# A change to a kernel

A Trainium2 kernel in raw Bass. Each change is traced through the code before it is run; then its result is given, and at the end why.

## The inputs

From the reference program:

~~~python
kernel_name = 'mk_conv_attn_hybrid_d2_conv_nchw384_r2_b8c695'
~~~

The reference program's inputs, by name, type and shape:

~~~text
x: float32 [8, 192, 32, 32]
L0_conv_q_w: float32 [192, 192]
L0_conv_q_gamma: float32 [192]
L0_conv_q_beta: float32 [192]
L0_conv_q_mean: float32 [192]
L0_conv_q_var: float32 [192]
L0_conv_k_w: float32 [192, 192]
L0_conv_k_gamma: float32 [192]
L0_conv_k_beta: float32 [192]
L0_conv_k_mean: float32 [192]
L0_conv_k_var: float32 [192]
L0_conv_v_w: float32 [192, 192]
L0_conv_v_gamma: float32 [192]
L0_conv_v_beta: float32 [192]
L0_conv_v_mean: float32 [192]
L0_conv_v_var: float32 [192]
L0_conv_p_w: float32 [192, 192]
L0_conv_p_gamma: float32 [192]
L0_conv_p_beta: float32 [192]
L0_conv_p_mean: float32 [192]
L0_conv_p_var: float32 [192]
L1_attn_Wq: float32 [192, 192]
L1_attn_Wk: float32 [192, 192]
L1_attn_Wv: float32 [192, 192]
L1_attn_Wo: float32 [192, 192]
L1_attn_bo: float32 [192]
L1_ffn_gate_w: float32 [192, 4]
L1_ffn_gate_b: float32 [4]
L1_ffn_w1: float32 [4, 192, 768]
L1_ffn_b1: float32 [4, 768]
L1_ffn_w2: float32 [4, 768, 192]
L1_ffn_b2: float32 [4, 192]
~~~

## The kernel

This version passes the check below. Parts that the changes do not touch are left out, as marked.

~~~python
from contextlib import ExitStack
import numpy as np
import concourse.bass as bass
from concourse import mybir
F32 = mybir.dt.float32
F16 = mybir.dt.float16
BF16 = mybir.dt.bfloat16
ALU = mybir.AluOpType
ACT = mybir.ActivationFunctionType
AX = mybir.AxisListType
B, C, N = 8, 192, 1024
P = 128
CC = C // 2
NT = N // P
QB = 512
NB = N // QB
TB = QB // P
TAIL = C - P
GROUPS = 32
SPIKE_HEADS = 8
HEADS, D = 6, C // 6
PAIRS = HEADS // 2
EXPERTS, HID = 4, 4 * C
HC = HID // P
CHUNKS = EXPERTS * HC
QK_PARTS = 3
COL_QK, COL_V = 0, 2 * C
COL_GATE = 3 * C
COL_W1 = COL_GATE + EXPERTS
IN_COLS = COL_W1 + EXPERTS * HID
OUT_CHUNKS = CHUNKS + 2
W_SCALE = 2.0 ** 6
U_SCALE = 2.0 ** 8
A_SCALE = 2.0 ** 4
P_SCALE = 2.0 ** 10
M_SCALE = 2.0 ** 8
SPIKE_SCALE = W_SCALE * 4
MAGIC = 1.5 * 2.0 ** 23
MASKED = -1.0e30
P_SHIFT = float(A_SCALE * A_SCALE * np.sqrt(D) * np.log(P_SCALE))
SPIKE_ATTN = float(np.float32((C // SPIKE_HEADS) ** -0.5 * 2)) / 64
K_ID, K_MKQ, K_MQK, K_GRP, K_BLK = 0, P, 2 * P, 3 * P, 3 * P + CC
K_ROW, K_TIE = 3 * P + 2 * CC, 3 * P + 2 * CC + 1
K_COLS = K_TIE + EXPERTS * EXPERTS
FRONT_STEPS, TAIL_STEPS = 53, 33
M_ITEMS = [(b, t, half, pair) for b in range(NB) for t in range(b * TB, (b + 1) * TB)
           for half in range(b + 1) for pair in range(PAIRS)]
E_ITEMS = [(b, pair, kc) for b in range(NB) for pair in range(PAIRS) for kc in range((b + 1) * TB)]
NM, NE = len(M_ITEMS), len(E_ITEMS)
PV_LAG = 2
HALVES = (slice(0, P // 2), slice(P // 2, P))
F_LAG = 3
N_P32, N_H = 5, 4
N_FILLS = 12
TAIL_AT = ({"wo": 20, "residual": 20, "norm": 24, "turn": 27, "high": 28, "low": 28, "scores": 31,
# ... lines 56 to 58 left out
FRONT_AT = {"stats": 3, "sums": 4.5, "sums2": 5.5, "variance": 5.5, "clip": 6, "xs": 8.5,
# ... lines 60 to 62 left out
PIECE_AT = (10, 12, 14, 16, 18, 20, 21.5)
PER_CHUNK = 2.75
NORM_PARTS = 3
NORM_STEPS = 4
PV_BANK = (0, 1, 0, 1, 0, 1)
H_BANK = (0, 6) + tuple(i % 2 for i in range(2, NB * CHUNKS))
def maximum_step(i):
    return FRONT_AT["maxima"] + int(2 * i / PER_CHUNK) / 2
class Aside:
    def __init__(self, part):
        self.part = part
        self.due = next(part, None)
    def until(self, step):
        while self.due is not None and self.due <= step:
            self.due = next(self.part, None)
    def finish(self):
        while self.due is not None:
            self.due = next(self.part, None)
class Count:
    def __init__(self):
        self.n = 0
    def more(self, n):
        self.n += n
        return self.n
def run_ends():
    return [j for j, (b, pair, kc) in enumerate(E_ITEMS) if kc == (b + 1) * TB - 1]
def build(nc, x_ch, x_tok, consts, w_conv, bn_rows, bn_q, w_in, w_out, b1, b2, gate_b, out):
    with ExitStack() as ctx:
        def sb(name, shape, dt):
            return ctx.enter_context(nc.sbuf_tensor(name, shape, dt))
        per_image = {}
        def sem(name, gain=0):
            handle = ctx.enter_context(nc.semaphore(name))
            per_image[handle.name] = gain
            return handle
        def at(s, img, n):
            return img * per_image[s.name] + n
        def whole(s):
            return per_image[s.name]
        kst = sb("kst", [P, K_COLS], F32)
# ... lines 103 to 106 left out
        ident = kst[:, K_ID:K_ID + P]
        group = kst[0:CC, K_GRP:K_GRP + CC]
        block_diag = kst[0:CC, K_BLK:K_BLK + CC]
        NCV = 4 * C
        wc_h = sb("wc_h", [CC + 1, 2, NCV], F16)
        wc_l = sb("wc_l", [CC + 1, 2, NCV], F16)
        q_sb = sb("q_sb", [CC, 2, 2], F32)
# ... lines 114 to 121 left out
        xc = sb("xc", [CC, 2, N], F32)
        xt = sb("xt", [P, NT, C], F32)
        tmp = sb("tmp", [P, NT * 2 * C], F32)
        xs = sb("xs", [CC + 1, 2, N], F16)
# ... lines 126 to 136 left out
        qk_all = sb("qk_all", [P, 2 * QK_PARTS * N], F16)
# ... lines 138 to 140 left out
        ROWS = ((0, 0), (0, 1), (1, 0))
        v32 = sb("v32", [P, NT * PAIRS, 3 * D], F32)
        v32_heads = v32[:, :, :].rearrange("p g (a d) -> p g a d", a=3)
        room32 = sb("room32", [P, 3 * 2 * QB], F32)
# ... lines 145 to 171 left out
            def __init__(self, name, tiles):
                self.stats = sb(name + "_stats", [P, tiles, 6], F32)
                self.sums = sb(name + "_sums", [P, 3, tiles], F32)
                self.mean = sb(name + "_mean", [P, tiles], F32)
                self.var = sb(name + "_var", [P, tiles], F32)
                self.pow = sb(name + "_pow", [P, tiles], F32)
                self.tmp = sb(name + "_tmp", [P, tiles], F32)
                self.rstd = sb(name + "_rstd", [P, tiles], F32)
# ... lines 180 to 183 left out
        m16 = sb("m16", [P, NT, HEADS, 2], F16)
        mrow = sb("mrow", [2 * HEADS, N], F16)
        gsc = sb("gsc", [P, TB, EXPERTS], F32)
        gex = sb("gex", [P, TB, EXPERTS], F32)
        gpr = sb("gpr", [P, TB, EXPERTS], F32)
        gt1 = sb("gt1", [P, TB], F32)
        gt2 = sb("gt2", [P, TB], F32)
        gcmp = sb("gcmp", [P, TB, EXPERTS, EXPERTS], F32)
        gcm2 = sb("gcm2", [P, TB, EXPERTS, EXPERTS], F32)
        gcnt = sb("gcnt", [P, TB, EXPERTS], F32)
        gate = sb("gate", [P, NT, EXPERTS], F32)
        b2_ones = sb("b2_ones", [P, P], F16)
        bn_st = qk_all[0:CC + 1, 0:24 * C].bitcast(F32).rearrange("p (k c) -> p k c", k=4)
        bn_t = room32[0:CC + 1, 0:9 * C].rearrange("p (k c) -> p k c", k=3)
        bq_st = sb("bq_st", [CC, 2, 4], F32)
        bq_t = sb("bq_t", [CC, 4, 2], F32)
        wc = u[0:CC + 1, :, :].rearrange("p t c -> p (t c)")[:, 0:2 * NCV].rearrange("p (c n) -> p c n", c=2)
        acc_flat = acc[:, :, :].rearrange("p t c -> p (t c)")
        b2_st = acc_flat[0:2, 0:4 * C]
        b2_t = acc_flat[0:2, 4 * C:6 * C].bitcast(F16)
        ps = ctx.enter_context(nc.psum_tensor("ps", [P, 8, QB], F32))
        small_in = sem("small_in")
        rows_in = sem("rows_in")
        late_in = sem("late_in")
        stage_in = [sem("stage_in0"), sem("stage_in1")]
        stage_hi = sem("stage_hi")
        stage_lo = sem("stage_lo")
        setup_dve = sem("setup_dve")
        setup_pool = sem("setup_pool")
        setup_act = sem("setup_act")
        consts_ready = sem("consts_ready")
        b2_ready = sem("b2_ready")
        x_ch_in = sem("x_ch_in", 16)
        x_tok_in = sem("x_tok_in", 16)
        front_step = sem("front_step", FRONT_STEPS)
        gn_rhs = sem("gn_rhs", 2)
        gn_ps = sem("gn_ps", 2)
        var_ready = sem("var_ready", 2)
        pow_done = sem("pow_done", 2)
        gn_ready = sem("gn_ready", 1)
        x_relu = sem("x_relu", 2)
        xs_ready = sem("xs_ready", 2)
        q_ps = sem("q_ps", 2 * NB)
# ... lines 227 to 273 left out
        h_ps = sem("h_ps", NB * CHUNKS)
        h_act = sem("h_act", NB * CHUNKS)
        h_hi = sem("h_hi", NB * CHUNKS)
        h_lo = sem("h_lo", NB * CHUNKS)
        f2_done = sem("f2_done", NB * CHUNKS)
        y_used = sem("y_used", NB * EXPERTS)
        stored = sem("stored", 16 * NB)
        W = 2048
        pieces = [(kind, c0, min(W, IN_COLS - c0)) for kind in ("head", "tail")
                  for c0 in range(0, IN_COLS, W)]
        FLAT = OUT_CHUNKS * C
        pieces += [("out", c0, min(W, FLAT - c0)) for c0 in range(0, FLAT, W)]
        n_small, n_rows, n_late = 2, 3, 3
        wout_h_flat = wout_h[:, :, :].rearrange("p k c -> p (k c)")
        wout_l_flat = wout_l[:, :, :].rearrange("p k c -> p (k c)")
        block = ctx.enter_context(nc.Block())
        @block.sync
        def _(sp):
            def load(img):
                sp.wait_ge(xs_ready, at(xs_ready, img, 0))
                sp.dma_start(xc[:, :, :], x_ch[img]).then_inc(x_ch_in, 16)
                sp.wait_ge(t1_ready, at(t1_ready, img, 0))
                sp.dma_start(xt[:, :, :], x_tok[img]).then_inc(x_tok_in, 16)
            def spread(img):
                for b in range(NB):
                    tok = slice(b * QB, (b + 1) * QB)
                    sp.wait_ge(qk_hi, at(qk_hi, img, QK_PARTS * (b + 1)))
                    sp.wait_ge(qk_lo, at(qk_lo, img, QK_PARTS * (b + 1)))
                    for r in range(4):
                        row = slice(D * r, D * r + D)
                        for n, (q, k) in enumerate(ROWS):
                            dst = slice(D * n, D * n + D)
                            if r < 2:
                                sp.dma_start(q4[dst, r:HEADS:4, tok], qk[row, q, 0:3:2, tok])\
                                  .then_inc(heads_in[b], 16)
                            else:
                                sp.dma_start(q4[dst, r, tok], qk[row, q, 0, tok]).then_inc(heads_in[b], 16)
                for b in range(NB):
                    sp.wait_ge(mrow_done, at(mrow_done, img, b + 1))
                    for h in range(HEADS):
                        sp.dma_start(q4[3 * D:3 * D + 2, h, b * QB:(b + 1) * QB],
                                     mrow[2 * h:2 * h + 2, b * QB:(b + 1) * QB])\
                          .then_inc(mrow_in[b], 16)
            sp.dma_start(kst[:, :], consts).then_inc(small_in, 16)
            sp.dma_start(xc[:, :, :], x_ch[0]).then_inc(x_ch_in, 16)
            sp.dma_start(wc[0:CC, :, :], w_conv).then_inc(small_in, 16)
            for n, (kind, c0, w) in enumerate(pieces):
                if n >= 2:
                    sp.wait_ge(stage_lo, n - 1)
                src = {"head": w_in[0], "tail": w_in[1], "out": w_out}[kind][:, c0:c0 + w]
                sp.dma_start(stage[:, n % 2, 0:w], src).then_inc(stage_in[n % 2], 16)
            for img in range(B - 1):
                spread(img)
                load(img + 1)
            spread(B - 1)
        @block.tensor
        def _(pe):
            def project(dst, high, low, cols, tok, tokens_stationary):
                for n, (w, a, c) in enumerate(((win_h, high, 0), (win_l, high, 0), (win_h, low, 0),
                                               (win_t, high, 1), (win_t, low, 1))):
                    lhs, rhs = w[:, cols], a[:, c, tok]
                    if tokens_stationary:
                        lhs, rhs = rhs, lhs
                    mm = pe.matmul(dst, lhs, rhs, start=(n == 0), stop=(n == 4))
                return mm
            def transpose_block(b, bank):
                for t in range(TB):
                    for c in range(2):
                        mm = pe.transpose(ps[:, bank + c, t * P:(t + 1) * P],
                                          u[:, b * TB + t, c * P:(c + 1) * P], ident)
                return mm
            def maximum_rows(img, b, bank):
                pe.wait_ge(m_split, at(m_split, img, b + 1))
                for t in range(TB):
                    mm = pe.matmul(ps[0:2 * HEADS, bank, t * P:(t + 1) * P],
                                   m16[:, b * TB + t, :, :].rearrange("p h two -> p (h two)"),
                                   ident16[:, :], start=True, stop=True)
                mm.then_inc(mrow_ps, 1)
# ... lines 352 to 372 left out
            def front(img, later):
# ... lines 374 to 438 left out
                for i in range(QK_PARTS * NB):
# ... lines 440 to 444 left out
                    project(ps[:, 4 + i % 4, :], ah, al, slice(COL_QK + j * P, COL_QK + (j + 1) * P),
                            slice(b * QB, (b + 1) * QB), False).then_inc(qk_ps, 1)
                for t in range(NT):
                    if t % 4 == 0:
# ... lines 449 to 487 left out
            def tail(img, b, later):
# ... lines 489 to 494 left out
                A, BB = CHUNKS, CHUNKS + 1
# ... lines 496 to 547 left out
            def experts(img, following):
# ... lines 549 to 585 left out
                for i in range(NB * CHUNKS + F_LAG):
                    if i < NB * CHUNKS:
                        hidden(i)
                    following.until(i - 0.5)
                    if i >= F_LAG and (i - F_LAG) % HC == 0:
                        aside.until(i)
                        following.until(i)
                    if i >= F_LAG:
                        expert_out(i - F_LAG)
                    aside.until(i)
                    following.until(i)
                following.finish()
            first = Aside(front(0, False))
            first.until(FRONT_AT["sums2"])
            pe.wait_ge(consts_ready, 1)
            first.until(FRONT_AT["turn"])
            pe.wait_ge(stage_lo, len(pieces))
            first.finish()
            pe.wait_ge(b2_ready, 1)
            attend(0, False)
            for img in range(B - 1):
                experts(img, Aside(front(img + 1, True)))
                attend(img + 1, True)
            experts(B - 1, Aside(iter(())))
        @block.scalar
        def _(act):
            def rows_of_maxima(img, b, bank):
                act.wait_ge(mrow_ps, at(mrow_ps, img, b + 1))
                act.activation(mrow[:, b * QB:(b + 1) * QB], ps[0:2 * HEADS, bank, :], ACT.Copy)\
                   .then_inc(mrow_done, 1)
            def front(img, later):
                yield FRONT_AT["xs"] - 1
                act.wait_ge(gn_ready, at(gn_ready, img, 1))
                if later:
                    act.wait_ge(o_lo, at(o_lo, img, 0))
                tx = tmp[0:CC, 0:2 * N].rearrange("p (c n) -> p c n", c=2)
                for c in range(2):
                    yield FRONT_AT["xs"] - 1 + c
                    act.activation(tx[:, c, :], xc[:, c, :], ACT.Relu, scale=g_rstd[:, c:c + 1],
                                   bias=gn_b[:, c:c + 1]).then_inc(x_relu, 1)
                for i in range(2 * NB):
                    b, m = divmod(i, 2)
                    if m == 0:
                        yield FRONT_AT["q"] + 2 * b
                    act.wait_ge(q_ps, at(q_ps, img, i + 1))
                    act.activation(tx[:, m, b * QB:(b + 1) * QB], ps[0:CC, 6 - 2 * b + m, :], ACT.Relu,
                                   scale=q_sb[:, m, 0:1], bias=q_sb[:, m, 1:2]).then_inc(q_relu, 1)
                for t in range(NT):
                    if t % 2 == 0:
                        yield FRONT_AT["kv"] + t // 2
                    if t == 0:
                        act.wait_ge(q_int, at(q_int, img, NB))
                    act.wait_ge(kv_ps, at(kv_ps, img, t + 1))
                    act.activation(tmp[:, t * 2 * C:(t + 1) * 2 * C], ps[:, 4 + (t + 2) % 4, 0:2 * C],
                                   ACT.Relu, scale=1 / SPIKE_SCALE).then_inc(kv_relu, 1)
                for b in range(NB):
                    yield FRONT_AT["high"] + b
                    act.wait_ge(a_tr, at(a_tr, img, b + 1))
                    act.activation(ah[:, :, b * QB:(b + 1) * QB], ps[:, 4 + 2 * b:6 + 2 * b, :],
                                   ACT.Copy, scale=U_SCALE).then_inc(ah_done, 1)
                for i in range(QK_PARTS * NB):
                    b, j = divmod(i, QK_PARTS)
                    yield FRONT_AT["qk"] + (i + 1) // 2
                    act.wait_ge(qk_ps, at(qk_ps, img, i + 1))
                    act.activation(qk[:, 0, j, b * QB:(b + 1) * QB], ps[:, 4 + i % 4, :], ACT.Copy,
                                   scale=A_SCALE / (U_SCALE * W_SCALE)).then_inc(qk_hi, 1)
                for t in range(0, NT, 2):
                    if t % 4 == 0:
                        yield FRONT_AT["v"] + t // 4
                    if t == 0:
                        if later:
                            act.wait_ge(pv_done, at(pv_done, img, 0))
                    act.wait_ge(v_ps, at(v_ps, img, t // 2 + 1))
                    act.activation(v32_heads[:, t * PAIRS:(t + 2) * PAIRS, 0:3:2, :],
                                   ps[:, 4 + t // 2, 0:2 * C].rearrange("p (g a d) -> p g a d", a=2, d=D),
                                   ACT.Copy,
                                   scale=A_SCALE / (U_SCALE * W_SCALE)).then_inc(v_hi, 1)
                yield maximum_step(NM // 2 - 1)
                rows_of_maxima(img, 0, 4)
            def high_of_output(img, run):
                b, pair = divmod(run, PAIRS)
                act.wait_ge(o_done, at(o_done, img, run + 1))
                rows = slice(2 * D * (pair % 2), 2 * D * (pair % 2) + 2 * D)
                act.activation(o_h[rows, pair // 2, b * QB:(b + 1) * QB],
                               o32[rows, pair // 2, b * QB:(b + 1) * QB], ACT.Copy)\
                   .then_inc(o_hi, 1)
            def store(img, b):
                act.wait_ge(y_used, at(y_used, img, (b + 1) * EXPERTS))
                act.dma_start(out[img, :, b * TB:(b + 1) * TB, :], acc[:, b * TB:(b + 1) * TB, :])\
                   .then_inc(stored, 16)
# ... lines 676 to 713 left out
            def experts(img, following):
                aside = Aside(tail(img, 1))
                for i in range(NB * CHUNKS):
# ... lines 717 to 722 left out
                    act.activation(h32[:, i % N_H, :], ps[:, H_BANK[i], :], ACT.Gelu,
                                   scale=1 / (U_SCALE * W_SCALE), bias=b1_sb[:, n:n + 1])\
                       .then_inc(h_act, 1)
                    if i >= N_H:
                        act.wait_ge(f2_done, at(f2_done, img, i - N_H + 1))
                    act.wait_ge(h_act, at(h_act, img, i + 1))
                    act.activation(h_h[:, i % N_H, :], h32[:, i % N_H, :], ACT.Copy, scale=A_SCALE)\
                       .then_inc(h_hi, 1)
                    aside.until(i)
                    following.until(i)
                    if i == CHUNKS + 4:
                        store(img, 0)
                following.finish()
            for b in range(2):
                rows = slice(b * CC, CC + b)
                act.dma_start(bn_st[rows, :, :], bn_rows[rows]).then_inc(rows_in, 16)
            act.dma_start(bq_st[:, :, :], bn_q).then_inc(rows_in, 16)
            act.dma_start(xt[:, :, :], x_tok[0]).then_inc(x_tok_in, 16)
            for dst, src in ((b1_sb[:, :], b1), (b2_st[:, :], b2), (gb_sb[:, :, :], gate_b)):
                act.dma_start(dst, src).then_inc(late_in, 16)
            act.wait_ge(setup_dve, 2)
            act.activation(bn_t[:, 1, :], bn_t[:, 0, :], ACT.Sqrt).then_inc(setup_act, 1)
            act.activation(bq_t[:, 1, :], bq_t[:, 0, :], ACT.Sqrt).then_inc(setup_act, 1)
            first = Aside(front(0, False))
            for n, (kind, c0, w) in enumerate(pieces):
                act.wait_ge(stage_in[n % 2], 16 * (n // 2 + 1))
                src = stage[:, n % 2, 0:w]
                dst = {"head": win_h, "tail": win_t, "out": wout_h_flat}[kind][:, c0:c0 + w]
                act.activation(dst, src, ACT.Copy, scale=W_SCALE).then_inc(stage_hi, 1)
                if n:
                    first.until(PIECE_AT[n])
            act.wait_ge(late_in, 16 * n_late)
            first.finish()
            attend(0)
            for img in range(B - 1):
# ... lines 758 to 763 left out
        def _(pool):
# ... lines 765 to 770 left out
            for n, (dst, value) in enumerate(fills):
                nc.gpsimd.memset(dst, value).then_inc(setup_pool, 1)
                pool.wait_ge(setup_pool, n + 1)
            def group_power(img):
                pool.wait_ge(var_ready, at(var_ready, img, 1))
                nc.gpsimd.tensor_tensor(g_st[1][:, :], g_st[0][:, :], minus_half[0:CC, 0:2], ALU.pow)\
                  .then_inc(pow_done, 1)
# ... lines 778 to 791 left out
            def attend(img):
# ... lines 793 to 796 left out
                def low_of_output(run):
                    b, pair = divmod(run, PAIRS)
                    if run:
                        pool.wait_ge(o_lo, at(o_lo, img, run))
                    pool.wait_ge(o_hi, at(o_hi, img, run + 1))
                    rows = slice(2 * D * (pair % 2), 2 * D * (pair % 2) + 2 * D)
                    where = (rows, pair // 2, slice(b * QB, (b + 1) * QB))
                    nc.gpsimd.tensor_tensor(o_l[where], o32[where], o_h[where], ALU.subtract).then_inc(o_lo, 1)
                def power_of_tail(b):
                    pool.wait_ge(var2_ready, at(var2_ready, img, b + 1))
                    nc.gpsimd.tensor_tensor(norm2.pow[:, :], norm2.var[:, :], minus_half[:, 0:TB], ALU.pow)\
                      .then_inc(pow2_done, 1)
# ... lines 809 to 814 left out
            def gate_exp_of_block_1(img):
                pool.wait_ge(gate_sub, at(gate_sub, img, 2))
                nc.gpsimd.tensor_tensor(gex[:, :, :], euler[:, :, :], gsc[:, :, :], ALU.pow)\
                  .then_inc(gate_exp, 1)
# ... lines 819 to 826 left out
        def _(dve):
            V = nc.vector
            def norm_statistics(norm, img, src, tiles, step, steps, signal):
                for n, t in enumerate(tiles):
                    V.bn_stats(norm.stats[:, n, :], src[:, t, :]).then_inc(step, 1)
                dve.wait_ge(step, at(step, img, steps.more(len(tiles))))
                even, odd = norm.stats[:, :, 0:3], norm.stats[:, :, 3:6]
                V.tensor_tensor(norm.sums[:, 0, :], even[:, :, 1], odd[:, :, 1], ALU.add).then_inc(step, 1)
                V.tensor_tensor(norm.sums[:, 1, :], even[:, :, 1], odd[:, :, 1], ALU.subtract).then_inc(step, 1)
                V.tensor_tensor(norm.sums[:, 2, :], even[:, :, 2], odd[:, :, 2], ALU.add).then_inc(step, 1)
                dve.wait_ge(step, at(step, img, steps.more(3)))
                V.tensor_scalar(norm.mean[:, :], norm.sums[:, 0, :], 1 / 2, None, ALU.mult).then_inc(step, 1)
                V.scalar_tensor_tensor(out=norm.sums[:, 1, :], in0=norm.sums[:, 1, :], scalar=1 / 4,
                                       in1=norm.sums[:, 1, :], op0=ALU.mult, op1=ALU.mult).then_inc(step, 1)
                V.tensor_scalar(norm.sums[:, 2, :], norm.sums[:, 2, :], 1 / C, 1e-5, ALU.mult, ALU.add)\
                 .then_inc(step, 1)
# ... lines 843 to 845 left out
            def refine(img, v, y, a, rstd, step, steps):
                V.tensor_tensor(a, y, y, ALU.mult).then_inc(step, 1)
                dve.wait_ge(step, at(step, img, steps.more(1)))
                V.scalar_tensor_tensor(out=a, in0=a, scalar=-0.5, in1=v, op0=ALU.mult, op1=ALU.mult).then_inc(step, 1)
                dve.wait_ge(step, at(step, img, steps.more(1)))
                V.scalar_tensor_tensor(out=rstd, in0=a, scalar=1.5, in1=y, op0=ALU.add, op1=ALU.mult).then_inc(step, 1)
                dve.wait_ge(step, at(step, img, steps.more(1)))
            def normalized_block(norm, img, src, b, tiles, step, steps, signal):
                for n, t in zip(tiles, range(b * TB, (b + 1) * TB)):
                    V.tensor_scalar(u[:, t, 0:C], src[:, t, :], norm.mean[:, n:n + 1],
                                    norm.rstd[:, n:n + 1], ALU.subtract, ALU.mult).then_inc(step, 1)
                dve.wait_ge(step, at(step, img, steps.more(TB)))
                V.tensor_copy(u[:, b * TB:(b + 1) * TB, C:], u[:, b * TB:(b + 1) * TB, P:C])\
                 .then_inc(signal, 1)
            def front(img, later):
                steps = Count()
                yield FRONT_AT["stats"]
                dve.wait_ge(x_ch_in, at(x_ch_in, img, 16))
                for c in range(2):
                    for s in range(2):
                        V.bn_stats(gn_st[:, c, s, :], xc[:, c, s * 512:(s + 1) * 512]).then_inc(front_step, 1)
                dve.wait_ge(front_step, at(front_step, img, steps.more(4)))
                part = gn_st[:, :, :, :].rearrange("p c s (o k) -> p c (s o) k", o=2)
                V.tensor_reduce(gn_s[:, :], part[:, :, :, 1], AX.X, ALU.add).then_inc(gn_rhs, 1)
                yield FRONT_AT["sums"]
                dve.wait_ge(gn_ps, at(gn_ps, img, 1))
                V.tensor_scalar(gn_m[:, :], ps[0:CC, 7, 0:2], 1 / 4, None, ALU.mult).then_inc(front_step, 1)
                dve.wait_ge(front_step, at(front_step, img, steps.more(1)))
                V.tensor_tensor(gn_d[:, :, :], part[:, :, :, 1],
                                gn_m[:, :, None].broadcast_to([CC, 2, 4]), ALU.subtract).then_inc(front_step, 1)
                dve.wait_ge(front_step, at(front_step, img, steps.more(1)))
                V.tensor_tensor(gn_d[:, :, :], gn_d[:, :, :], gn_d[:, :, :], ALU.mult).then_inc(front_step, 1)
                dve.wait_ge(front_step, at(front_step, img, steps.more(1)))
                V.scalar_tensor_tensor(out=gn_d[:, :, :], in0=part[:, :, :, 2], scalar=4 / N,
                                       in1=gn_d[:, :, :], op0=ALU.mult, op1=ALU.add).then_inc(front_step, 1)
                dve.wait_ge(front_step, at(front_step, img, steps.more(1)))
                V.tensor_reduce(gn_v[:, :], gn_d[:, :, :], AX.X, ALU.add).then_inc(gn_rhs, 1)
                yield FRONT_AT["variance"]
                dve.wait_ge(gn_ps, at(gn_ps, img, 2))
# ... lines 885 to 892 left out
                def spike(dst, t, signal):
                    V.tensor_scalar(t, t, 4.0, MAGIC, ALU.min, ALU.add).then_inc(front_step, 1)
                    dve.wait_ge(front_step, at(front_step, img, steps.more(1)))
                    V.tensor_scalar(dst, t, MAGIC, None, ALU.subtract).then_inc(signal, 1)
                for c in range(2):
                    yield FRONT_AT["xs"] + c
# ... lines 899 to 914 left out
                V.tensor_tensor(kv32[:, :, :], ps[0:CC, 4, 0:C].rearrange("p (m e) -> p m e", m=2),
                                block_diag[:, None, :].broadcast_to([CC, 2, CC]), ALU.mult).then_inc(front_step, 1)
                dve.wait_ge(front_step, at(front_step, img, steps.more(1)))
                V.tensor_copy(kv_h[:, :, :], kv32[:, :, :]).then_inc(front_step, 1)
# ... lines 919 to 921 left out
                for b in range(NB):
# ... lines 923 to 927 left out
                    V.tensor_scalar(ai[0:CC, :, b * QB:(b + 1) * QB], tx[:, :, b * QB:(b + 1) * QB],
                                    MAGIC, MAGIC, ALU.add, ALU.subtract).then_inc(a_int, 1)
                for i in range(NT // 2):
                    if i % 2 == 0:
# ... lines 932 to 952 left out
                for b in range(NB):
                    yield FRONT_AT["low"] + b
                    dve.wait_ge(ah_done, at(ah_done, img, b + 1))
                    V.scalar_tensor_tensor(out=al[:, :, b * QB:(b + 1) * QB],
                                           in0=ps[:, 4 + 2 * b:6 + 2 * b, :], scalar=U_SCALE,
                                           in1=ah[:, :, b * QB:(b + 1) * QB], op0=ALU.mult,
                                           op1=ALU.subtract).then_inc(al_done, 1)
                for i in range(QK_PARTS * NB):
                    b, j = divmod(i, QK_PARTS)
# ... lines 962 to 964 left out
                    V.scalar_tensor_tensor(out=qk[:, 1, j, tok], in0=ps[:, 4 + i % 4, :],
                                           scalar=A_SCALE / (U_SCALE * W_SCALE), in1=qk[:, 0, j, tok],
                                           op0=ALU.mult, op1=ALU.subtract).then_inc(qk_lo, 1)
                for i, (b, t, half, pair) in enumerate(M_ITEMS):
                    yield maximum_step(i)
# ... lines 970 to 975 left out
                    if i + 1 in (NM // 3, NM):
# ... lines 977 to 982 left out
                        V.tensor_scalar(mx[:, 0, rows, :], mx[:, 0, rows, :], P_SHIFT, -1 / M_SCALE,
                                        ALU.subtract, ALU.mult).then_inc(front_step, 1)
                        dve.wait_ge(front_step, at(front_step, img, steps.more(1)))
                        V.tensor_copy(m16[:, rows, :, 0], mx[:, 0, rows, :]).then_inc(front_step, 1)
                        dve.wait_ge(front_step, at(front_step, img, steps.more(1)))
                        V.tensor_tensor(m16[:, rows, :, 1], mx[:, 0, rows, :], m16[:, rows, :, 0],
                                        ALU.subtract).then_inc(m_split, 1)
                assert steps.n == FRONT_STEPS, steps.n
            def tail(img, b, later):
# ... lines 992 to 997 left out
                for i in range(2):
                    n = b * TB + 2 * i
                    dve.wait_ge(wo_ps, at(wo_ps, img, 2 * b + i + 1))
                    V.scalar_tensor_tensor(
                        out=acc[:, n:n + 2, :],
                        in0=ps[:, bank + i, 0:2 * C].rearrange("p (t c) -> p t c", t=2),
                        scalar=1 / (A_SCALE * W_SCALE), in1=t1[:, n:n + 2, :],
                        op0=ALU.mult, op1=ALU.add).then_inc(tail_step, 1)
                dve.wait_ge(tail_step, at(tail_step, img, steps.more(2)))
                norm_statistics(norm2, img, acc, range(b * TB, (b + 1) * TB), tail_step, steps, var2_ready)
# ... lines 1008 to 1014 left out
                V.scalar_tensor_tensor(out=ul[:, :, b * QB:(b + 1) * QB],
                                       in0=ps[:, bank:bank + 2, :], scalar=U_SCALE,
                                       in1=uh[:, :, b * QB:(b + 1) * QB], op0=ALU.mult,
                                       op1=ALU.subtract).then_inc(ul_done, 1)
                yield when["gate"]
                tiles = slice(b * TB, (b + 1) * TB)
# ... lines 1021 to 1032 left out
                dve.wait_ge(gate_exp, at(gate_exp, img, b + 1))
                V.tensor_reduce(gt1[:, :], gex[:, :, :], AX.X, ALU.add).then_inc(tail_step, 1)
                dve.wait_ge(tail_step, at(tail_step, img, steps.more(1)))
                V.reciprocal(gt2[:, :], gt1[:, :]).then_inc(tail_step, 1)
                dve.wait_ge(tail_step, at(tail_step, img, steps.more(1)))
                V.tensor_tensor(gpr[:, :, :], gex[:, :, :], gt2[:, :, None].broadcast_to(each), ALU.mult)\
# ... lines 1039 to 1051 left out
                dve.wait_ge(tail_step, at(tail_step, img, steps.more(2)))
                V.tensor_tensor(gcmp[:, :, :, :], gcmp[:, :, :, :], gcm2[:, :, :, :], ALU.add).then_inc(tail_step, 1)
                dve.wait_ge(tail_step, at(tail_step, img, steps.more(1)))
                V.tensor_reduce(gcnt[:, :, :], gcmp[:, :, :, :], AX.X, ALU.add).then_inc(tail_step, 1)
                dve.wait_ge(tail_step, at(tail_step, img, steps.more(1)))
                V.scalar_tensor_tensor(out=gpr[:, :, :], in0=gcnt[:, :, :], scalar=2.0,
                                       in1=gpr[:, :, :], op0=ALU.is_lt, op1=ALU.mult).then_inc(tail_step, 1)
                dve.wait_ge(tail_step, at(tail_step, img, steps.more(1)))
                V.tensor_reduce(gt1[:, :], gpr[:, :, :], AX.X, ALU.add).then_inc(tail_step, 1)
                dve.wait_ge(tail_step, at(tail_step, img, steps.more(1)))
                V.tensor_scalar(gt1[:, :], gt1[:, :], 1e-9, None, ALU.add).then_inc(tail_step, 1)
                dve.wait_ge(tail_step, at(tail_step, img, steps.more(1)))
                V.reciprocal(gt2[:, :], gt1[:, :]).then_inc(tail_step, 1)
                dve.wait_ge(tail_step, at(tail_step, img, steps.more(1)))
                V.scalar_tensor_tensor(out=gate[:, tiles, :], in0=gpr[:, :, :],
# ... lines 1067 to 1071 left out
            def attend(img, later):
                def normalize(run, part):
# ... lines 1074 to 1079 left out
                    elif part == 1:
# ... lines 1081 to 1086 left out
                        V.transpose(rden.rearrange("p (k j) -> p k j", j=D),
                                    rcp[:, :, None].broadcast_to([P, QB // D, D])).then_inc(rden_ready, 1)
                    else:
                        dve.wait_ge(rden_ready, at(rden_ready, img, done + 4))
# ... lines 1091 to 1108 left out
            def experts(img, following):
                def add_expert(y):
                    b, e = divmod(y, EXPERTS)
                    dve.wait_ge(f2_done, at(f2_done, img, (y + 1) * HC))
                    for t in range(TB):
                        n = b * TB + t
                        if y and t == 0:
                            dve.wait_ge(y_used, at(y_used, img, y))
                        ins = V.scalar_tensor_tensor(
                            out=acc[:, n, :], in0=ps[:, 2 + t // 2, (t % 2) * C:(t % 2 + 1) * C],
                            scalar=gate[:, n, e:e + 1], in1=acc[:, n, :], op0=ALU.mult, op1=ALU.add)
                    ins.then_inc(y_used, 1)
                aside = Aside(tail(img, 1, True))
                for i in range(NB * CHUNKS + F_LAG):
# ... lines 1123 to 1125 left out
                    if i < NB * CHUNKS:
# ... lines 1127 to 1130 left out
                        V.scalar_tensor_tensor(out=h_l[:, s, :], in0=h32[:, s, :], scalar=A_SCALE,
                                               in1=h_h[:, s, :], op0=ALU.mult, op1=ALU.subtract)\
                         .then_inc(h_lo, 1)
                    aside.until(i)
                    following.until(i)
                following.finish()
            setup = Count()
            def step(ins):
                ins.then_inc(setup_dve, 1)
                dve.wait_ge(setup_dve, setup.more(1))
            def newton(y, v, a, into):
                step(V.tensor_tensor(a, y, y, ALU.mult))
                step(V.scalar_tensor_tensor(out=a, in0=a, scalar=-0.5, in1=v, op0=ALU.mult, op1=ALU.mult))
                step(V.scalar_tensor_tensor(out=into, in0=a, scalar=1.5, in1=y, op0=ALU.add, op1=ALU.mult))
            first = Aside(front(0, False))
            dve.wait_ge(rows_in, 16 * n_rows)
            step(V.tensor_scalar(bn_t[:, 0, :], bn_st[:, 3, :], 1e-5, None, ALU.add))
            step(V.tensor_scalar(bq_t[:, 0, :], bq_st[:, :, 3], 1e-5, None, ALU.add))
            dve.wait_ge(small_in, 16 * n_small)
            first.until(FRONT_AT["stats"])
            step(V.tensor_copy(ident16[:, :], ident))
            step(V.tensor_copy(identb[:, :], ident))
            step(V.tensor_scalar(mask_kq[:, :], kst[:, K_MKQ:K_MKQ + P], MASKED, None, ALU.mult))
            step(V.tensor_scalar(mask_qk[:, :], kst[:, K_MQK:K_MQK + P], MASKED, None, ALU.mult))
            first.until(FRONT_AT["sums"])
            dve.wait_ge(setup_act, 2)
            step(V.reciprocal(bn_t[:, 1, :], bn_t[:, 1, :]))
            first.until(FRONT_AT["variance"])
            newton(bn_t[:, 1, :], bn_t[:, 0, :], bn_t[:, 2, :], bn_t[:, 1, :])
            first.until(FRONT_AT["clip"])
            step(V.reciprocal(bq_t[:, 1, :], bq_t[:, 1, :]))
            newton(bq_t[:, 1, :], bq_t[:, 0, :], bq_t[:, 2, :], bq_t[:, 1, :])
            step(V.tensor_tensor(bq_t[:, 2, :], bq_t[:, 1, :], bq_st[:, :, 0], ALU.mult))
            step(V.tensor_tensor(bq_t[:, 3, :], bq_t[:, 2, :], bq_st[:, :, 2], ALU.mult))
            step(V.tensor_tensor(q_sb[:, :, 1], bq_st[:, :, 1], bq_t[:, 3, :], ALU.subtract))
            step(V.tensor_scalar(q_sb[:, :, 0], bq_t[:, 2, :], 1 / SPIKE_SCALE, None, ALU.mult))
            step(V.tensor_tensor(bn_t[:, 0, :], bn_t[:, 1, :], bn_st[:, 0, :], ALU.mult))
            step(V.tensor_tensor(bn_t[:, 1, :], bn_t[:, 0, :], bn_st[:, 2, :], ALU.mult))
            step(V.tensor_tensor(bn_t[:, 2, :], bn_st[:, 1, :], bn_t[:, 1, :], ALU.subtract))
            for c in range(2):
                step(V.tensor_scalar(wc[0:CC, c, 0:C], wc[0:CC, c, 0:C], W_SCALE, None, ALU.mult))
                step(V.scalar_tensor_tensor(out=wc[0:CC, c, C:], in0=wc[0:CC, c, C:], scalar=W_SCALE,
                                            in1=bn_t[0:CC, 0, :], op0=ALU.mult, op1=ALU.mult))
            dve.wait_ge(setup_pool, N_FILLS)
            step(V.tensor_scalar(wc[CC:CC + 1, 0, C:], bn_t[CC:CC + 1, 2, :], SPIKE_SCALE, None, ALU.mult))
            step(V.tensor_copy(wc_h[:, :, :], wc))
            step(V.tensor_tensor(wc_l[:, :, :], wc, wc_h[:, :, :], ALU.subtract))
            V.memset(gate[:, :, :], 0.0).then_inc(consts_ready, 1)
            first.until(FRONT_AT["xs"] + 1)
            for n, (kind, c0, w) in enumerate(pieces):
                dve.wait_ge(stage_hi, n + 1)
                rows = slice(TAIL, P) if kind == "tail" else slice(0, P)
                hi = {"head": win_h, "tail": win_t, "out": wout_h_flat}[kind][rows, c0:c0 + w]
                lo = {"head": win_l, "tail": win_t, "out": wout_l_flat}[kind][rows, c0:c0 + w]
                V.scalar_tensor_tensor(out=lo, in0=stage[rows, n % 2, 0:w], scalar=W_SCALE, in1=hi,
                                       op0=ALU.mult, op1=ALU.subtract).then_inc(stage_lo, 1)
                first.until(PIECE_AT[n])
            first.until(FRONT_AT["maxima"] - 0.5)
            dve.wait_ge(late_in, 16 * n_late)
            step(V.tensor_scalar(b2_t[:, :], b2_st[:, :], W_SCALE, None, ALU.mult))
            step(V.tensor_scalar(b2_st[:, :], b2_st[:, :], W_SCALE, None, ALU.mult))
            step(V.tensor_scalar(b2_t[:, :], b2_t[:, :], kst[0:2, K_ROW:K_ROW + 1], None, ALU.mult))
            V.tensor_tensor(b2_sb[0:2, :], b2_st[:, :], b2_t[:, :], ALU.subtract).then_inc(b2_ready, 1)
            first.finish()
            attend(0, False)
            for img in range(B - 1):
# ... lines 1197 to 1199 left out
def constants():
    k = np.zeros((P, K_COLS), np.float32)
    i = np.arange(P)
    k[:, K_ID:K_ID + P] = np.eye(P)
    k[:, K_MKQ:K_MKQ + P] = i[:, None] > i[None, :]
    k[:, K_MQK:K_MQK + P] = i[None, :] > i[:, None]
    c = np.arange(CC)
    per = C // GROUPS
    k[:CC, K_GRP:K_GRP + CC] = (c[:, None] // per == c[None, :] // per) / per
    hd = C // SPIKE_HEADS
    k[:CC, K_BLK:K_BLK + CC] = c[:, None] // hd == c[None, :] // hd
    k[:, K_ROW] = i
    e = np.arange(EXPERTS)
    k[:, K_TIE:] = (e[None, :] < e[:, None]).ravel()
    return k
def kernel(**inputs):
    import concourse.bacc as bacc
    from concourse.bass_utils import run_bass_kernel_spmd
    g = {k: np.asarray(v) for k, v in inputs.items()}
    x = g["x"].reshape(B, C, N)
    def halves(a):
        return a.reshape(2, CC, -1).transpose(1, 0, 2)
    conv = np.concatenate([g[f"L0_conv_{p}_w"].T for p in "qkvp"], axis=1)
    conv = halves(conv)
    rows = np.stack([np.concatenate([g[f"L0_conv_{p}_{what}"] for p in "kvp"])
                     for what in ("gamma", "beta", "mean", "var")])
    bn_q = halves(np.stack([g[f"L0_conv_q_{what}"] for what in ("gamma", "beta", "mean", "var")], axis=1))
    wq, wk = g["L1_attn_Wq"], g["L1_attn_Wk"]
    w_in = np.concatenate([wq[:, :P], wk[:, :P], wq[:, P:], wk[:, P:], g["L1_attn_Wv"], g["L1_ffn_gate_w"],
                           g["L1_ffn_w1"].transpose(1, 0, 2).reshape(C, EXPERTS * HID)], axis=1)
    w_in = np.stack([w_in[:P], np.concatenate([w_in[P:], w_in[P:]])])
    w_out = np.zeros((P, OUT_CHUNKS, C), np.float32)
    w_out[:, :CHUNKS] = g["L1_ffn_w2"].reshape(CHUNKS, P, C).transpose(1, 0, 2)
    w_out[:, CHUNKS] = g["L1_attn_Wo"][:P]
    w_out[:TAIL, CHUNKS + 1] = g["L1_attn_Wo"][P:]
    w_out[TAIL, CHUNKS + 1] = g["L1_attn_bo"]
    arrays = {
        "x_ch": x.reshape(B, 2, CC, N).transpose(0, 2, 1, 3),
        "x_tok": x.transpose(0, 2, 1).reshape(B, NT, P, C).transpose(0, 2, 1, 3),
        "consts": constants(),
        "w_conv": conv,
        "bn_rows": np.broadcast_to(rows, (CC + 1, 4, 3 * C)),
        "bn_q": bn_q,
        "w_in": w_in,
        "w_out": w_out.reshape(P, OUT_CHUNKS * C),
        "b1": g["L1_ffn_b1"].reshape(CHUNKS, P).T,
        "b2": np.broadcast_to(g["L1_ffn_b2"].reshape(1, EXPERTS * C), (2, EXPERTS * C)),
        "gate_b": np.broadcast_to(g["L1_ffn_gate_b"], (P, NT, EXPERTS)),
    }
    arrays = {k: np.ascontiguousarray(v) for k, v in arrays.items()}
    nc = bacc.Bacc("TRN2", target_bir_lowering=False, num_devices=1)
    aps = [nc.dram_tensor(k, a.shape, mybir.dt.from_np(a.dtype), kind="ExternalInput").ap()
           for k, a in arrays.items()]
    out = nc.dram_tensor("out", (B, P, NT, C), F32, kind="ExternalOutput").ap()
    build(nc, *aps, out)
    r = run_bass_kernel_spmd(nc, [arrays], core_ids=[0])
    y = r.results[0]["out"]
    return y.transpose(0, 3, 2, 1).reshape(B, C, 32, 32)
~~~

## The check

Each version is built for the chip and then run in the instruction-level simulator with its race detector on. The run must end, and the outputs must be finite and agree with the reference within bounds. A version can fail by a data race, a semaphore race, a deadlock, NaN or inf, wrong values, a read of memory that it has not written, or a refusal by the build. The simulator fills memory that was never written with NaN and refuses most reads of bytes that still belong to an earlier tile.

## Change 1, to the kernel above

~~~diff
--- before.py
+++ after.py
@@ -86,7 +86,7 @@
         return self.n
 def run_ends():
     return [j for j, (b, pair, kc) in enumerate(E_ITEMS) if kc == (b + 1) * TB - 1]
-def build(nc, x_ch, x_tok, consts, w_conv, bn_rows, bn_q, w_in, w_out, b1, b2, gate_b, out):
+def build(nc, x_ch, x_tok, consts, w_conv, bn, w_in, w_out, b1, b2, gate_b, out):
     with ExitStack() as ctx:
         def sb(name, shape, dt):
             return ctx.enter_context(nc.sbuf_tensor(name, shape, dt))
@@ -193,10 +193,8 @@
         gcnt = sb("gcnt", [P, TB, EXPERTS], F32)
         gate = sb("gate", [P, NT, EXPERTS], F32)
         b2_ones = sb("b2_ones", [P, P], F16)
-        bn_st = qk_all[0:CC + 1, 0:24 * C].bitcast(F32).rearrange("p (k c) -> p k c", k=4)
-        bn_t = room32[0:CC + 1, 0:9 * C].rearrange("p (k c) -> p k c", k=3)
-        bq_st = sb("bq_st", [CC, 2, 4], F32)
-        bq_t = sb("bq_t", [CC, 4, 2], F32)
+        bn_st = sb("bn_st", [CC, 8, 4], F32)
+        bn_t = sb("bn_t", [CC, 4, 8], F32)
         wc = u[0:CC + 1, :, :].rearrange("p t c -> p (t c)")[:, 0:2 * NCV].rearrange("p (c n) -> p c n", c=2)
         acc_flat = acc[:, :, :].rearrange("p t c -> p (t c)")
         b2_st = acc_flat[0:2, 0:4 * C]
@@ -211,6 +209,8 @@
         setup_dve = sem("setup_dve")
         setup_pool = sem("setup_pool")
         setup_act = sem("setup_act")
+        bn_ready = sem("bn_ready")
+        bn_ps = sem("bn_ps")
         consts_ready = sem("consts_ready")
         b2_ready = sem("b2_ready")
         x_ch_in = sem("x_ch_in", 16)
@@ -283,7 +283,7 @@
                   for c0 in range(0, IN_COLS, W)]
         FLAT = OUT_CHUNKS * C
         pieces += [("out", c0, min(W, FLAT - c0)) for c0 in range(0, FLAT, W)]
-        n_small, n_rows, n_late = 2, 3, 3
+        n_small, n_rows, n_late = 2, 1, 3
         wout_h_flat = wout_h[:, :, :].rearrange("p k c -> p (k c)")
         wout_l_flat = wout_l[:, :, :].rearrange("p k c -> p (k c)")
         block = ctx.enter_context(nc.Block())
@@ -314,9 +314,8 @@
                         sp.dma_start(q4[3 * D:3 * D + 2, h, b * QB:(b + 1) * QB],
                                      mrow[2 * h:2 * h + 2, b * QB:(b + 1) * QB])\
                           .then_inc(mrow_in[b], 16)
+            sp.dma_start(xc[:, :, :], x_ch[0]).then_inc(x_ch_in, 16)
             sp.dma_start(kst[:, :], consts).then_inc(small_in, 16)
-            sp.dma_start(xc[:, :, :], x_ch[0]).then_inc(x_ch_in, 16)
-            sp.dma_start(wc[0:CC, :, :], w_conv).then_inc(small_in, 16)
             for n, (kind, c0, w) in enumerate(pieces):
                 if n >= 2:
                     sp.wait_ge(stage_lo, n - 1)
@@ -596,6 +595,16 @@
                     following.until(i)
                 following.finish()
             first = Aside(front(0, False))
+            first.until(FRONT_AT["sums"])
+            pe.wait_ge(small_in, 16 * n_small)
+            pe.wait_ge(bn_ready, 2)
+            for what, n in ((bn_t[:, 2, :], 0), (bn_t[:, 3, :], 1)):
+                for p in range(3):
+                    for c in range(2):
+                        mm = pe.transpose(ps[0:CC + 1, p, n * C + c * CC:n * C + (c + 1) * CC],
+                                          what[:, 4 * c + 1 + p:4 * c + 2 + p].broadcast_to([CC, CC + 1]),
+                                          ident[0:CC, 0:CC])
+            mm.then_inc(bn_ps, 1)
             first.until(FRONT_AT["sums2"])
             pe.wait_ge(consts_ready, 1)
             first.until(FRONT_AT["turn"])
@@ -733,16 +742,13 @@
                     if i == CHUNKS + 4:
                         store(img, 0)
                 following.finish()
-            for b in range(2):
-                rows = slice(b * CC, CC + b)
-                act.dma_start(bn_st[rows, :, :], bn_rows[rows]).then_inc(rows_in, 16)
-            act.dma_start(bq_st[:, :, :], bn_q).then_inc(rows_in, 16)
+            act.dma_start(bn_st[:, :, :], bn).then_inc(rows_in, 16)
+            act.dma_start(wc[0:CC, :, :], w_conv).then_inc(small_in, 16)
             act.dma_start(xt[:, :, :], x_tok[0]).then_inc(x_tok_in, 16)
             for dst, src in ((b1_sb[:, :], b1), (b2_st[:, :], b2), (gb_sb[:, :, :], gate_b)):
                 act.dma_start(dst, src).then_inc(late_in, 16)
-            act.wait_ge(setup_dve, 2)
+            act.wait_ge(setup_dve, 1)
             act.activation(bn_t[:, 1, :], bn_t[:, 0, :], ACT.Sqrt).then_inc(setup_act, 1)
-            act.activation(bq_t[:, 1, :], bq_t[:, 0, :], ACT.Sqrt).then_inc(setup_act, 1)
             first = Aside(front(0, False))
             for n, (kind, c0, w) in enumerate(pieces):
                 act.wait_ge(stage_in[n % 2], 16 * (n // 2 + 1))
@@ -1144,39 +1150,38 @@
                 step(V.scalar_tensor_tensor(out=into, in0=a, scalar=1.5, in1=y, op0=ALU.add, op1=ALU.mult))
             first = Aside(front(0, False))
             dve.wait_ge(rows_in, 16 * n_rows)
-            step(V.tensor_scalar(bn_t[:, 0, :], bn_st[:, 3, :], 1e-5, None, ALU.add))
-            step(V.tensor_scalar(bq_t[:, 0, :], bq_st[:, :, 3], 1e-5, None, ALU.add))
+            step(V.tensor_scalar(bn_t[:, 0, :], bn_st[:, :, 3], 1e-5, None, ALU.add))
+            first.until(FRONT_AT["stats"])
+            dve.wait_ge(setup_act, 1)
+            step(V.reciprocal(bn_t[:, 1, :], bn_t[:, 1, :]))
+            newton(bn_t[:, 1, :], bn_t[:, 0, :], bn_t[:, 2, :], bn_t[:, 1, :])
+            step(V.tensor_tensor(bn_t[:, 2, :], bn_t[:, 1, :], bn_st[:, :, 0], ALU.mult))
+            step(V.tensor_tensor(bn_t[:, 0, :], bn_t[:, 2, :], bn_st[:, :, 2], ALU.mult))
+            V.tensor_tensor(bn_t[:, 3, :], bn_st[:, :, 1], bn_t[:, 0, :], ALU.subtract).then_inc(bn_ready, 1)
+            dve.wait_ge(bn_ready, 1)
+            V.tensor_copy(q_sb[:, :, 1], bn_t[:, 3, 0:8:4]).then_inc(bn_ready, 1)
+            step(V.tensor_scalar(q_sb[:, :, 0], bn_t[:, 2, 0:8:4], 1 / SPIKE_SCALE, None, ALU.mult))
+            first.until(FRONT_AT["sums"])
             dve.wait_ge(small_in, 16 * n_small)
-            first.until(FRONT_AT["stats"])
+            for c in range(2):
+                step(V.tensor_scalar(wc[0:CC, c, 0:C], wc[0:CC, c, 0:C], W_SCALE, None, ALU.mult))
+            first.until(FRONT_AT["clip"])
+            dve.wait_ge(bn_ps, 1)
+            for c in range(2):
+                three = wc[0:CC, c, C:].rearrange("p (k n) -> p k n", k=3)
+                step(V.scalar_tensor_tensor(out=three, in0=three, scalar=W_SCALE, in1=ps[0:CC, 0:3, 0:C],
+                                            op0=ALU.mult, op1=ALU.mult))
+            dve.wait_ge(setup_pool, N_FILLS)
+            step(V.tensor_scalar(wc[CC:CC + 1, 0, C:].rearrange("p (k n) -> p k n", k=3),
+                                 ps[CC:CC + 1, 0:3, C:2 * C], SPIKE_SCALE, None, ALU.mult))
+            step(V.tensor_copy(wc_h[:, :, :], wc))
+            step(V.tensor_tensor(wc_l[:, :, :], wc, wc_h[:, :, :], ALU.subtract))
+            V.memset(gate[:, :, :], 0.0).then_inc(consts_ready, 1)
+            first.until(FRONT_AT["xs"] + 1)
             step(V.tensor_copy(ident16[:, :], ident))
             step(V.tensor_copy(identb[:, :], ident))
             step(V.tensor_scalar(mask_kq[:, :], kst[:, K_MKQ:K_MKQ + P], MASKED, None, ALU.mult))
             step(V.tensor_scalar(mask_qk[:, :], kst[:, K_MQK:K_MQK + P], MASKED, None, ALU.mult))
-            first.until(FRONT_AT["sums"])
-            dve.wait_ge(setup_act, 2)
-            step(V.reciprocal(bn_t[:, 1, :], bn_t[:, 1, :]))
-            first.until(FRONT_AT["variance"])
-            newton(bn_t[:, 1, :], bn_t[:, 0, :], bn_t[:, 2, :], bn_t[:, 1, :])
-            first.until(FRONT_AT["clip"])
-            step(V.reciprocal(bq_t[:, 1, :], bq_t[:, 1, :]))
-            newton(bq_t[:, 1, :], bq_t[:, 0, :], bq_t[:, 2, :], bq_t[:, 1, :])
-            step(V.tensor_tensor(bq_t[:, 2, :], bq_t[:, 1, :], bq_st[:, :, 0], ALU.mult))
-            step(V.tensor_tensor(bq_t[:, 3, :], bq_t[:, 2, :], bq_st[:, :, 2], ALU.mult))
-            step(V.tensor_tensor(q_sb[:, :, 1], bq_st[:, :, 1], bq_t[:, 3, :], ALU.subtract))
-            step(V.tensor_scalar(q_sb[:, :, 0], bq_t[:, 2, :], 1 / SPIKE_SCALE, None, ALU.mult))
-            step(V.tensor_tensor(bn_t[:, 0, :], bn_t[:, 1, :], bn_st[:, 0, :], ALU.mult))
-            step(V.tensor_tensor(bn_t[:, 1, :], bn_t[:, 0, :], bn_st[:, 2, :], ALU.mult))
-            step(V.tensor_tensor(bn_t[:, 2, :], bn_st[:, 1, :], bn_t[:, 1, :], ALU.subtract))
-            for c in range(2):
-                step(V.tensor_scalar(wc[0:CC, c, 0:C], wc[0:CC, c, 0:C], W_SCALE, None, ALU.mult))
-                step(V.scalar_tensor_tensor(out=wc[0:CC, c, C:], in0=wc[0:CC, c, C:], scalar=W_SCALE,
-                                            in1=bn_t[0:CC, 0, :], op0=ALU.mult, op1=ALU.mult))
-            dve.wait_ge(setup_pool, N_FILLS)
-            step(V.tensor_scalar(wc[CC:CC + 1, 0, C:], bn_t[CC:CC + 1, 2, :], SPIKE_SCALE, None, ALU.mult))
-            step(V.tensor_copy(wc_h[:, :, :], wc))
-            step(V.tensor_tensor(wc_l[:, :, :], wc, wc_h[:, :, :], ALU.subtract))
-            V.memset(gate[:, :, :], 0.0).then_inc(consts_ready, 1)
-            first.until(FRONT_AT["xs"] + 1)
             for n, (kind, c0, w) in enumerate(pieces):
                 dve.wait_ge(stage_hi, n + 1)
                 rows = slice(TAIL, P) if kind == "tail" else slice(0, P)
@@ -1221,9 +1226,8 @@
         return a.reshape(2, CC, -1).transpose(1, 0, 2)
     conv = np.concatenate([g[f"L0_conv_{p}_w"].T for p in "qkvp"], axis=1)
     conv = halves(conv)
-    rows = np.stack([np.concatenate([g[f"L0_conv_{p}_{what}"] for p in "kvp"])
-                     for what in ("gamma", "beta", "mean", "var")])
-    bn_q = halves(np.stack([g[f"L0_conv_q_{what}"] for what in ("gamma", "beta", "mean", "var")], axis=1))
+    bn = np.stack([np.stack([g[f"L0_conv_{p}_{what}"] for what in ("gamma", "beta", "mean", "var")], axis=1)
+                   for p in "qkvp"], axis=1).reshape(2, CC, 4, 4).transpose(1, 0, 2, 3)
     wq, wk = g["L1_attn_Wq"], g["L1_attn_Wk"]
     w_in = np.concatenate([wq[:, :P], wk[:, :P], wq[:, P:], wk[:, P:], g["L1_attn_Wv"], g["L1_ffn_gate_w"],
                            g["L1_ffn_w1"].transpose(1, 0, 2).reshape(C, EXPERTS * HID)], axis=1)
@@ -1238,8 +1242,7 @@
         "x_tok": x.transpose(0, 2, 1).reshape(B, NT, P, C).transpose(0, 2, 1, 3),
         "consts": constants(),
         "w_conv": conv,
-        "bn_rows": np.broadcast_to(rows, (CC + 1, 4, 3 * C)),
-        "bn_q": bn_q,
+        "bn": bn.reshape(CC, 8, 4),
         "w_in": w_in,
         "w_out": w_out.reshape(P, OUT_CHUNKS * C),
         "b1": g["L1_ffn_b1"].reshape(CHUNKS, P).T,
~~~

### Trace

1. The hunks in order.
   - `build` takes `bn` instead of `bn_rows, bn_q`.
   - `bn_st` [96,8,4] and `bn_t` [96,4,8] become own SBUF tensors. They no longer alias `qk_all` and `room32`, and `bq_st` and `bq_t` go.
   - Semaphores `bn_ready` and `bn_ps` are new, and `n_rows` goes from 3 to 1.
   - On SP, `xc` is loaded before `kst`, and `wc` moves to ACT's queue (`small_in`).
   - PE gets `first.until(FRONT_AT["sums"])`, two waits and 12 transposes into banks 0 to 2.
   - ACT gets one `bn` load, the `wc` load, one Sqrt and a wait for `setup_dve` of 1.
   - The DVE setup is reordered: the batch norm arithmetic runs per channel, the `small_in` wait comes later, and the identities and masks follow `consts_ready`.
   - The host packs `bn`.

2. Host layout. The inner stack gives [C,4 what] and the outer gives [C,4 conv,4 what]. `reshape(2, CC, 4, 4).transpose(1, 0, 2, 3)` and the reshape put conv p of half c at row 4c+p of `bn` [96,8,4]. Row 0:8:4 is q for both halves, and 4c+1+p is k, v, p. The dict order x_ch, x_tok, consts, w_conv, bn, w_in matches the parameters. This is consistent.

3. Arithmetic. `bn_t[0]` = var + 1e-5 and `bn_t[1]` = 1/sqrt, refined with `bn_t[2]` as scratch. Then `bn_t[2]` = rstd·gamma (index 0), `bn_t[0]` = that·mean (index 2) and `bn_t[3]` = beta − that. The q columns go to `q_sb` as before. Each `step` waits for its own increment, and the write of `bn_t[3]` is followed by `dve.wait_ge(bn_ready, 1)` before the copy. Values agree with the removed formulas.

4. ACT and DVE handshake. DVE's first step makes `setup_dve` 1, ACT waits 1, writes `bn_t[:, 1, :]` and increments `setup_act` to 1, and DVE waits 1 before the reciprocal. `rows_in` gets 16 from one load and the wait is 16·1. No cycle.

5. Transposes. Input `what[:, k:k+1]` is broadcast to [96,97], identity `ident[0:CC, 0:CC]` is [96,96] and the output is [97,96]. Columns are n·192+c·96, so the last is 288 to 383, inside the 512 of a bank. Bank p holds the scale of output channel c·96+i at 0:192 and the bias at 192:384 on all 97 rows. DVE reads `ps[0:CC, 0:3, 0:C]` as its only PSUM operand, and row 96 from `ps[CC:CC+1, 0:3, C:2 * C]`, both starting at a quadrant boundary. Shapes [96,3,192] and [1,3,192] match `three` and the rearranged row. Legal.

6. Does anything write banks 0 to 2 before DVE has read them? After the transposes PE runs to "sums2", whose result DVE reads in bank 7, and then `pe.wait_ge(consts_ready, 1)`. That increment follows the reads. `bn_ps` sits on the last transpose; the Trainium skill, on TensorE, has MATMULs complete in program order, so one increment covers all twelve.

7. Deadlock? DVE signals `gn_rhs` 1 in stats, then `bn_ready` 2, then waits `gn_ps` 1. PE's sums part needs `gn_rhs` 1, and its transposes need `bn_ready` 2 and `small_in` 32. DVE's variance part needs `gn_ps` 2, which PE reaches after the transposes. All requirements point backward.

8. Moved identities. `ident16`, `identb` and the masks are now written after `consts_ready`. `maximum_rows` waits `m_split`, which DVE raises later. PE also has `pe.wait_ge(stage_lo, len(pieces))` after "turn" and before `first.finish()`, and those increments follow the mask steps. Readers at or before "turn" lie in left-out front lines; the printed `transpose_block` uses `ident` from `kst`, not the fp16 copy.

9. `small_in` from two queues. The two loads add 16 each, and both printed waits ask for 32. The value 32 needs both complete, so the wait is unambiguous. For `wc`, DVE's first access follows its wait.

10. `kst` is the other half of `small_in`. Who reads it first, and behind which wait? The removed order on DVE was `dve.wait_ge(small_in, 16 * n_small)` and then `first.until(FRONT_AT["stats"])`, whose end raises `gn_rhs`. Anything PE did after `gn_rhs` 1 therefore came after the `kst` load. The group-mean matmul, which fills `ps[0:CC, 7, 0:2]` for DVE's "sums" part, takes its [96,96] operand from `group = kst[0:CC, K_GRP:K_GRP + CC]`, the only such averaging constant printed.

11. In the new order DVE waits `rows_in`, does one step, and runs stats behind `x_ch_in` only. `gn_rhs` reaches 1 with no wait on `small_in`; DVE's own wait now follows `first.until(FRONT_AT["sums"])`. On PE, `first.until(FRONT_AT["sums"])` stands before `pe.wait_ge(small_in, 16 * n_small)`. Aside runs every part due at or before 4.5, and DVE's part at that same key waits `gn_ps` 1, so the first group matmul belongs in that call.

12. Does the SP order cover it? `xc` is now issued first and `kst` second. The Trainium skill, on DMA, says nothing orders DMAs across the 16 engines and that only the completion semaphore tells that data has landed. The wait for `x_ch_in` therefore says nothing of `kst`, and neither does ACT's `rows_in`. The late PE wait protects the transposes' `ident`, not the matmul ahead of it.

13. Could PE's front contain its own `small_in` wait? Those lines (374 to 438) are left out. The printed passing code obtained the order through DVE's wait placed before stats, although stats itself reads only `xc`. That placement makes a second wait inside front unnecessary. The point stays open, but no printed line closes it.

14. Space. The two new tensors take 128+128 bytes per partition against 64 removed, a small growth. `qk_all` and `room32` merely lose an early use.

15. Weighing. Arithmetic, layout, PSUM banks and handshakes hold. The one exposed access is PE's first group matmul reading `kst` against SP's DMA write of it, with the chain through DVE cut. This is met in the first image, very early. If no hidden wait stands in PE's front, the forecast is an unordered DMA write and PE read of the same SBUF bytes, reported as a data race, ahead of any NaN from unlanded bytes.

Verdict before the run: it fails with a data race (chance of passing: 36 in 100).

### Result

The version failed with a data race.

~~~text
RaceCondition: Single-core race (core 0)
READ(kst) without proper synchronization with prior op WRITE(kst) that updates small_in to 16, but this READ only waited on small_in >= 0. The prior op is SDMA packets on HWDGE queue of SP (qSPDynamicHW) engines 0,1,2,3,4,5,6,7,8,9,10,11,12,13,14,15 (#1 on engine 0).
Prior Instruction I-53 :  SP DMACopy out=[dt.float32@kst_set:[[593, 128], [1, 593]]] in=[dt.float32@consts_set:[[593, 128], [1, 593]]] queue=qSPDynamicHW mode=Copy oob_is_err=True cce_op=AluOpType.bypass single_packet=False ant_dge_precooked=True  update:S[small_in]+=16
Current Instruction I-433 :  PE Matmult wait:S[gn_rhs]>=1 out=[dt.float32@ps_set+3584:[[4096, 96], [1, 2]]] in=[dt.float32@gn_s_set:[[2, 96], [1, 2]], dt.float32@kst_set+384:[[593, 96], [1, 96]]] start_tensor_calc=True stop_tensor_calc=True tile_size=(128, 128) tile_position=(0, 0)  update:S[gn_ps]++1
~~~

## Trying a fix

Step 11 found this: I-433 is PE's group matmul, released by gn_rhs of 1, reading kst from column 384, which is K_GRP. I-53 is SP's kst load, raising small_in to 16, while PE had waited for none of small_in. The wait must precede PE's front.

~~~diff
--- before.py
+++ after.py
@@ -595,7 +595,7 @@
                     following.until(i)
                 following.finish()
+            pe.wait_ge(small_in, 16 * n_small)
             first = Aside(front(0, False))
             first.until(FRONT_AT["sums"])
-            pe.wait_ge(small_in, 16 * n_small)
             pe.wait_ge(bn_ready, 2)
             for what, n in ((bn_t[:, 2, :], 0), (bn_t[:, 3, :], 1)):
~~~

PE now waits for small_in of 32, both loads, before any part of its front, so the group matmul and the transposes both follow the kst load. Neither load waits for anything on SP or ACT, so no cycle arises, and no count changes. The remaining risk is a fault that the first one hid, such as a left-out reader of the moved identities or the fp32 transposes of a broadcast column. That risk looks modest. Chance of passing: 86 in 100.

The patched version passed the check.

The run confirms that this wait closes the race; the patched version was not run on a chip. The patch cures the fault, but PE's first group matmul now also waits for the `wc` load, which it does not read. A semaphore for `kst` alone would avoid that. "The wait must precede PE's front" is too strong: it need only precede the first read of `kst`, inside the "sums" call.

## Why change 1 failed

The deciding rule is in the Trainium skill on DMA: a DMA's full completion count shows that its data landed, and here PE had waited for none of `small_in`. Before the change, DVE's `small_in` wait ahead of stats gave PE that order through `gn_rhs`. A chip could multiply by stale or partly landed constants if the load is late (not run).

The trace in hindsight. The forecast was right. Steps 10 to 12 decided it, and they hold. Step 13 left open whether PE's left-out front lines hold their own `small_in` wait; the message settles that the matmul had none. Step 10 inferred the reader of `group` from a single printed constant, since the matmul line is left out; the message confirms it. Step 8 rests partly on left-out front lines; the check of the patched version reports nothing there.

To carry over. When a semaphore wait moves later on one engine, list the other engines that got their order from it through a later signal, and check that each is still ordered after the DMA before its own first read, by its own wait or by a signal that follows such a wait. Include reads issued inside a generator call placed ahead of the new wait.
